# A change to a kernel

A Trainium2 kernel in raw Bass. Each change is traced through the code before it is run; then its result is given, and at the end why.

## The inputs

From the reference program:

~~~python
kernel_name = 'mk_conv_preact_d2_conv_nchw256_f6e5a5'
~~~

The reference program's inputs, by name, type and shape:

~~~text
x: float32 [1, 256, 96, 96]
L0_conv_Wq: float32 [256, 256]
L0_conv_bq: float32 [256]
L0_conv_Wk: float32 [256, 256]
L0_conv_bk: float32 [256]
L0_conv_Wv: float32 [256, 256]
L0_conv_bv: float32 [256]
L1_conv_Wc: float32 [256, 256]
L1_conv_bc: float32 [256]
L1_conv_Woff: float32 [4, 2, 256]
L1_conv_boff: float32 [4, 2]
L1_conv_Wwt: float32 [4, 256]
L1_conv_bwt: float32 [4]
~~~

## The kernel

This version passes the check below. Parts that the changes do not touch are left out, as marked.

~~~python
import itertools
from contextlib import ExitStack
import numpy as np
import concourse.bass as bass
from concourse import mybir
F32 = mybir.dt.float32
BF16 = mybir.dt.bfloat16
F32R = mybir.dt.float32r
U32 = mybir.dt.uint32
ALU = mybir.AluOpType
ACT = mybir.ActivationFunctionType
AX_X = mybir.AxisListType.X
ds = bass.ds
P = 128
C, H, W = 256, 96, 96
HW = H * W
CB = C // P
NT = HW // P
# ... lines 19 to 21 left out
HEADS = 4
NFLOW = 3 * HEADS
# ... lines 24 to 26 left out
CHUNK = 512
# ... lines 28 to 73 left out
        for to in range(3):
# ... lines 75 to 96 left out
def build(nc, x, WqT, bq, WvT, bv, WpT, bp, out):
# ... lines 98 to 102 left out
    with ExitStack() as ctx:
# ... lines 104 to 107 left out
        ps = ctx.enter_context(nc.psum_tensor("ps", [P, 8, CHUNK], F32))
        xs = sb("xs", [P, CB, HW])
        ident = sb("ident", [P, P])
# ... lines 111 to 138 left out
        with ExitStack() as c0:
# ... lines 140 to 160 left out
            with ExitStack() as c1:
# ... lines 162 to 213 left out
                with nc.Block(no_gpsimd_drain=True) as block:
                    @block.sync
                    def _(sp):
                        for t in range(CB):
                            first = 0
# ... lines 219 to 233 left out
                        sp.dma_start(column("eye3")[0:3, :], k_["ident"][0:3, 0:3]).then_inc(bq_landed, 16)
                        sp.dma_start(ident[:, :], k_["ident"]).then_inc(bq_landed, 16)
# ... lines 236 to 239 left out
                    def _(dve):
# ... lines 241 to 259 left out
                        def normalise(t):
# ... lines 261 to 271 left out
                            V.tensor_tensor(e, sq, var, ALU.add).then_inc(var_in, 1)
# ... lines 273 to 296 left out
                        V.tensor_tensor(column("bvp"), column("bvp"), ps[:, 7, 4:6], ALU.add).then_inc(bvp_ready, 1)
# ... lines 298 to 321 left out
                        def rounded(n, u):
                            dve.wait_ge(abs_free, n + (CB * NQ + 1))
                            dve.wait_ge(transposed, n + 1)
                            V.tensor_scalar(u_ring[u][:, :], t_ring[u][:, :], ROUND, -ROUND,
                                            ALU.add, ALU.add).then_inc(u_ready, 1)
# ... lines 327 to 339 left out
                    def _(pool):
# ... lines 341 to 362 left out
                        for t in range(CB):
                            pool.wait_ge(scale_ready, t + 1)
                            with pool.Fori(0, NQ // 2) as j:
                                for u in range(2):
# ... lines 367 to 370 left out
                                    nc.gpsimd.tensor_scalar(t_ring[u][:, :], a_ring[u][:, :], column("less_mn")[:, t:t + 1],
                                                            column("sc")[:, t:t + 1], ALU.add, ALU.mult).then_inc(abs_free, 1)
                    @block.scalar
                    def _(act):
                        S = nc.scalar
# ... lines 376 to 407 left out
                        def two_steps(t, pair):
                            nxt = (t, pair + 1) if pair + 1 < half else (t + 1, 0)
                            for u in range(2):
                                act.wait_ge(abs_free, t * NQ + 2 * pair + u + CB * NQ + 1)
# ... lines 412 to 421 left out
                    def _(pe):
                        T = nc.tensor
# ... lines 424 to 508 left out
                        for t in range(CB):
                            nothing(t, True)
                            with pe.Fori(0, FOURS - (t == CB - 1)) as j:
# ... lines 512 to 515 left out
            with ExitStack() as c3:
# ... lines 517 to 523 left out
                grid = sb0("grid", [P, NT, NFLOW])
# ... lines 525 to 580 left out
                    return c3.enter_context(nc.sbuf_tensor(name, shape, dt))
                QUAD = 4 * C
                FLOWS = slice(C, C + 2 * HEADS)
                HEADS_COLS = slice(C, NPROJ)
                PAIRS = NT // 2
                LAST = PAIRS - 1
                BY_HEAD = ((3, 3, 3, 2), (3, 3, 2, 2), (3, 3, 3, 3), (3, 3, 3, 3))
                def kind(t):
                    return t % 2 + (2 if t >= NT - 2 else 0)
                BY_POOL = (0, 0)
# ... lines 591 to 597 stand in the diff
                TURNS = []
                for t in range(NT + 1):
                    rest = [(t - 1, n) for n in range(HALF, ND[kind(t - 1)])] if t > 0 else []
                    first = [(t, n) for n in range(HALF)] if t < NT else []
                    both = itertools.zip_longest(rest, first)
                    TURNS.append([a for two in both for a in two if a is not None])
                PLACE = {a: i for i, a in enumerate(itertools.chain(*TURNS))}
                SIZES = [1, 3, 8] + [12] * 5
                MOST = max(SIZES)
                FIRST = [sum(SIZES[:g]) for g in range(len(SIZES))]
                assert sum(SIZES) == NT
                GROUP_OF = [g for g, n in enumerate(SIZES) for _ in range(n)]
                UP_FRONT = 3
                FLOWS_AHEAD = 20
                weights = sb3("weights", [P, NT, HEADS, 4])
                wsum = sb3("wsum", [P, NT])
                index = sb3("index", [P, NT, HEADS], U32)
# ... lines 615 to 618 left out
                part_sum = sb3("part_sum", [P, PARTS, C])
                parted = sem("parted")
                pos = sb3("pos", [P, MOST, NFLOW])
                low = sb3("low", [P, MOST, 2 * HEADS])
                base = sb3("base", [P, MOST, 2 * HEADS])
                off = sb3("off", [P, MOST, 2 * HEADS])
                row = sb3("row", [P, MOST, HEADS])
                tent = sb3("tent", [P, 2, MOST, 2 * HEADS])
                top = sb3("top", [P, MOST])
                expo = sb3("expo", [P, MOST, HEADS])
                total = sb3("total", [P, MOST])
                share = sb3("share", [P, MOST])
                wy = sb3("wy", [P, 2, MOST, HEADS])
                FEWER = (slice(0, 119), slice(119, P))
                ON_FEWER = range(4, LAST, 5)
                DIAGS = 4
                assert max(NP) < 8
                v_flat = v[:, :, :].rearrange("p c n -> p (c n)")
                places = [v_flat[:, i * QUAD:(i + 1) * QUAD] for i in range(CB * HW // QUAD)]
                places += [stage_all[:, i, :] for i in range(2)]
                RING = 4
                assert len(places) == DIAGS + RING * HEADS
                def place_of(t, k):
                    return DIAGS + t % RING * HEADS + k
                def use_of(t):
                    return t // RING + 1
                ROLLED = (FIRST[5] - FLOWS_AHEAD) // 2
                NO_FLOWS = (NT - FLOWS_AHEAD) // 2
                assert (ROLLED - FIRST[4] // 2 + FLOWS_AHEAD // 2) % (MOST // 2) == 0 and ROLLED % 2 == 0 and NO_FLOWS % 2 == 0
                ahead = [sb3(f"ahead{i}", [P, CB, 2 * P])[:, :, :] for i in range(2)]
                ahead_ready = sem("ahead_ready")
                diag = [[a[:, n * P:(n + 1) * P] for n in range(max(NP))] for a in places[:DIAGS]]
                diag_sum = [a[:, 7 * P:8 * P] for a in places[:DIAGS]]
                both_sums = [v_flat[:, 2 * u * QUAD:(2 * u + 2) * QUAD].rearrange("p (i n) -> p i n", i=2)[:, :, 7 * P:8 * P]
                             for u in range(DIAGS // 2)]
                sums = [wq[:, :, :], wvs[:, :, :]]
                sample = [pick_mask[:, :].rearrange("p (c n) -> p c n", c=CB), sb3("sample1", [P, CB, 2 * P])[:, :, :]]
# ... lines 656 to 669 left out
                flow_taken = sem("flow_taken")
# ... lines 671 to 676 left out
                weights_ready = sem("weights_ready")
                landed = {i: sem(f"landed{i}") for i in range(DIAGS, len(places))}
                added = sem("added")
                diag_ready = sem("diag_ready")
                sum_ready = sem("sum_ready")
                used = sem("used")
                joined = sem("joined")
                turned = sem("turned")
                sample_ready = sem("sample_ready")
# ... lines 686 to 693 stand in the diff
                    return PLACE[t, n] + 1
                def last_of_head(t, k):
                    return max(n for n, (head, _) in enumerate(ON_DVE[kind(t)]) if head == k)
                def diags_by(t):
                    return sum(NP[kind(i)] for i in range(t + 1))
                def used_by(t, k):
                    return t + 1
                with nc.Block(no_gpsimd_drain=True) as block:
                    @block.sync
                    def _(sp):
# ... lines 704 to 720 left out
                        for p in range(LAST):
                            sp.wait_ge(out_ready, p + 1)
                            here = slice(p * 2 * P, (p + 1) * 2 * P)
                            for rows in FEWER if p in ON_FEWER else (slice(0, P),):
                                sp.dma_start(out_c[rows, :, here], xs[rows, :, here]).then_inc(written, 16)
                        for i in range(2):
                            sp.wait_ge(out_ready, LAST + 1 + i)
                            here = slice((NT - 2 + i) * P, (NT - 1 + i) * P)
                            sp.dma_start(out_c[:, :, here], xs[:, :, here]).then_inc(written, 16)
                        sp.wait_ge(written, 16 * (PAIRS + 1 + len(ON_FEWER) * (len(FEWER) - 1)))
                    @block.gpsimd
                    def _(pool):
                        nc.gpsimd.memset(zeros, 0.0).then_inc(zeros_ready, 1)
                        def biased_grid():
                            pool.wait_ge(grid_landed, 32)
                            nc.gpsimd.tensor_scalar(bias_row[:, FLOWS], bias_row[:, FLOWS], W / (W - 1.0), 0.0, ALU.mult, ALU.add) \
                                .then_inc(bias_row_ready, 1)
                            pool.wait_ge(bias_row_ready, 1)
                            nc.gpsimd.tensor_tensor(grid[:, :, :], grid[:, :, :],
                                                    bias_row[:, None, HEADS_COLS].broadcast_to([P, NT, NFLOW]), ALU.add) \
                                .then_inc(grid_ready, 1)
                        for n in range(NCH + LAG):
# ... lines 743 to 751 left out
                            for cb in range(CB):
                                nc.gpsimd.tensor_tensor(xs[:, cb, here], xs[:, cb, here], v[:, cb, here], ALU.add) \
                                    .then_inc(x1_ready, 1)
                        for u in range(len(stored)):
                            pool.wait_ge(stored[u], 64 * (NCH // len(stored)))
                        pool.wait_ge(edges_stored, 32)
                        def begin_sum(t):
                            if t in FIRST:
                                pool.wait_ge(weights_ready, GROUP_OF[t] + 1)
# ... lines 761 to 767 stand in the diff
                        for t in range(NT):
                            if t in FIRST:
                                pool.wait_ge(index_ready, GROUP_OF[t] + 1)
                            for k in range(HEADS):
                                a = place_of(t, k)
                                if t >= RING:
                                    pool.wait_ge(added, added_by(t - RING, last_of_head(t - RING, k)))
                                    pool.wait_ge(used, used_by(t - RING, k))
                                nc.gpsimd.indirect_dma_start(places[a], None, table,
# ... lines 777 to 780 left out
                        for t in range(NT - POOL_LAG, NT):
                            begin_sum(t)
                    @block.vector
                    def _(dve):
# ... lines 785 to 789 left out
                        r = slice(2 * ROWS, STACK)
                        V.tensor_tensor(stack[r, :, :], both[r, :, :], stack[r, :, :].bitcast(F32), ALU.subtract) \
                            .then_inc(stack_ready, 1)
                        def square_sums(n):
                            for cb in range(CB):
# ... lines 795 to 797 left out
                                V.tensor_tensor(s2_ring[n % 2][cb][:, :], sq_ring[cb][:, :], ps[:, 2 * cb + 1, :],
                                                ALU.add).then_inc(s2_ready, 1)
# ... lines 800 to 824 left out
                        def product(n):
# ... lines 826 to 829 left out
                            V.scalar_tensor_tensor(v[:, :, columns(n)], both, 1.0, v[:, :, columns(n)],
                                                   ALU.add, ALU.mult).then_inc(y_ready, 1)
# ... lines 832 to 865 left out
                        V.tensor_tensor(column("e"), column("mean"), mv[:, 1, :], ALU.add).then_inc(var1_in, 1)
                        link(dve, V.tensor_scalar(column("mg"), ps[:, 0, 0:2], -1.0, None, ALU.mult))
                        for t in range(CB):
                            V.tensor_scalar(first_x[:, t, :], xs[:, t, 0:P], column("mg")[:, t:t + 1], None,
                                            ALU.add).then_inc(first_ready, 1)
                        dve.wait_ge(std1_out, 1)
                        link(dve, V.reciprocal(column("rstd1"), column("std")))
                        V.tensor_tensor(wps[:, :, HEADS_COLS], wp[:, :, HEADS_COLS],
                                        column("rstd1")[:, :, None].broadcast_to([P, CB, NFLOW]), ALU.mult).then_inc(wps_ready, 1)
# ... lines 875 to 881 left out
                        def locate(g):
                            n, t0 = SIZES[g], FIRST[g]
                            r = slice(0, n)
                            dve.wait_ge(flow_psum, t0 + n)
                            both = ps[:, flow_bank(g), 0:n * NFLOW].rearrange("p (t f) -> p t f", f=NFLOW)
                            V.tensor_tensor(pos[:, r, :], both, grid[:, t0:t0 + n, :], ALU.add).then_inc(flow_taken, 1)
                            dve.wait_ge(flow_taken, g + 1)
                            at = pos[:, r, 0:2 * HEADS]
                            below = mark(V.tensor_scalar(low[:, r, :], at, -0.5, 0.0, ALU.add, ALU.max))
                            dve.wait_ge(link_sem, below)
                            link(dve, V.tensor_scalar(base[:, r, :], low[:, r, :], W - 2.0, ROUND, ALU.min, ALU.add))
                            link(dve, V.tensor_scalar(low[:, r, :], base[:, r, :], 1.0, -ROUND, ALU.mult, ALU.add))
                            link(dve, V.scalar_tensor_tensor(row[:, r, :], pairs_of(low[:, r, :], 1), float(W),
                                                             pairs_of(low[:, r, :], 0), ALU.mult, ALU.add))
                            V.tensor_scalar(index[:, t0:t0 + n, :], row[:, r, :], float(W), None, ALU.add).then_inc(index_ready, 1)
                            V.tensor_tensor(off[:, r, :], low[:, r, :], at, ALU.subtract).then_inc(off_ready, 1)
                        def soften(g):
                            n = SIZES[g]
                            r = slice(0, n)
                            logit = pos[:, r, 2 * HEADS:NFLOW]
                            link(dve, V.tensor_reduce(top[:, r], logit, AX_X, ALU.max))
                            V.tensor_tensor(expo[:, r, :], logit, top[:, r, None].broadcast_to([P, n, HEADS]), ALU.subtract) \
                                .then_inc(expo_in, 1)
                        def weigh(g):
                            n, t0 = SIZES[g], FIRST[g]
                            r = slice(0, n)
                            dve.wait_ge(expo_out, g + 1)
                            link(dve, V.tensor_reduce(total[:, r], expo[:, r, :], AX_X, ALU.add))
                            link(dve, V.reciprocal(share[:, r], total[:, r]))
                            link(dve, V.tensor_tensor(expo[:, r, :], expo[:, r, :], share[:, r, None].broadcast_to([P, n, HEADS]),
# ... lines 912 to 921 left out
                            V.tensor_reduce(wsum[:, t0:t0 + n], weights[:, t0:t0 + n, :, :].rearrange("p t k q -> p t (k q)"),
                                            AX_X, ALU.add).then_inc(weights_ready, 1)
                        to_all = ps[:, 2, None, HEADS_COLS]
                        def shift(a, b):
                            return V.tensor_tensor(grid[:, a:b, :], to_all.broadcast_to([P, b - a, NFLOW]), grid[:, a:b, :], ALU.add)
# ... lines 927 to 930 left out
                        link(dve, shift(SIZES[0], up_front))
# ... lines 932 to 939 left out
                        soften(2)
                        weigh(2)
                        dve.wait_ge(bias_out, 2)
                        V.tensor_copy(bias[:, :], ps[:, 3, 0:C]).then_inc(bias_ready, 1)
                        link(dve, shift(up_front, NT))
                        def add(t, n):
                            p, i = t // 2, t % 2
                            mine = ON_DVE[kind(t)]
                            k, q = mine[n]
# ... lines 949 to 957 stand in the diff
                            if n == 0:
                                if p >= 1:
                                    dve.wait_ge(added, added_by(t - 2, ND[kind(t - 2)] - 1))
                                dve.wait_ge(parted, t + 1)
                                V.scalar_tensor_tensor(to, corner, weight, part_sum[:, t % PARTS, :], ALU.mult, ALU.add) \
                                    .then_inc(added, 1)
                            else:
# ... lines 965 to 1006 stand in the diff
                            V.tensor_tensor(here, ps[:, LAST_PROJECT[i], 0:2 * P].rearrange("p (c n) -> p c n", c=CB), here,
                                            ALU.add).then_inc(out_ready, 1)
                    @block.scalar
                    def _(act):
                        S = nc.scalar
                        def v_out(i):
                            chunk, bank = LATE_V[i]
                            act.wait_ge(late_v_psum, i + 1)
                            S.activation(v[:, 1, chunk * CHUNK:(chunk + 1) * CHUNK], ps[:, bank, :], ACT.Identity,
                                         bias=column("bvp")[:, 1:2]).then_inc(late_v_out, 1)
                        def square(n, cb):
# ... lines 1018 to 1020 left out
                            S.activation(sq_ring[cb][:, :], ps[:, 2 * cb, :], ACT.Square, scale=1.0 / HW)
                            S.activation(ps[:, 2 * cb + 1, :], ps[:, 2 * cb + 1, :], ACT.Square, scale=1.0 / HW) \
                                .then_inc(sq_ready, 1)
                        def root(n, cb):
                            act.wait_ge(s2_ready, 2 * n + cb + 1)
                            S.activation(s2_ring[n % 2][cb][:, :], s2_ring[n % 2][cb][:, :], ACT.Sqrt).then_inc(root_ready, 1)
                        def mask_out(r):
                            act.wait_ge(m_turned, r + 1)
                            S.copy(mask[0:SPLITS * BLOCKS, :], ps[0:SPLITS * BLOCKS, 5, 0:CHUNK // 2].bitcast(BF16)) \
                                .then_inc(mask_ready, 1)
                        def fill(n):
                            act.wait_ge(max_done, 2 * (n - 1) + 1)
                            S.copy(ps[:, 4, :], bias_q[:, :]).then_inc(bias_filled, 1)
                        def fill_second(n):
                            act.wait_ge(max_done, 2 * n)
                            S.copy(ps[:, 5, :], bias_q[:, :]).then_inc(second_filled, 1)
                        def leave(n, h):
# ... lines 1038 to 1040 left out
                            S.copy(stage[n % SLOTS][h].rearrange("p a c -> p (a c)"), ps[:, 6 + h, :]).then_inc(stage_ready, 1)
                        act.wait_ge(bias_psum, 1)
                        S.copy(bias_q[:, :], ps[:, 1, :]).then_inc(bias_kept, 1)
# ... lines 1044 to 1074 left out
                        S.activation(column("std"), ps[:, 3, 0:2], ACT.Sqrt, bias=column("eps")).then_inc(std1_out, 1)
                        def tents(g):
                            r = slice(0, SIZES[g])
# ... lines 1078 to 1080 left out
                            S.activation(tent[:, 0, r, :], off[:, r, :], ACT.Abs).then_inc(dist_ready, 1)
                            S.activation(tent[:, 1, r, :], off[:, r, :], ACT.Abs, bias=column("one")).then_inc(dist_ready, 1)
                            act.wait_ge(expo_in, g + 1)
                            S.activation(expo[:, r, :], expo[:, r, :], ACT.Exp).then_inc(expo_out, 1)
                            act.wait_ge(dist_ready, 2 * g + 2)
                            S.activation(tent[:, :, r, :], tent[:, :, r, :], ACT.Relu, scale=-1.0, bias=column("one")) \
                                .then_inc(tent_ready, 1)
                        def diags(t):
                            if t in FIRST:
                                act.wait_ge(weights_ready, GROUP_OF[t] + 1)
                            if t >= DIAGS:
                                act.wait_ge(used, used_by(t - DIAGS, HEADS - 1))
                            for n, (k, q) in enumerate(ON_PE[kind(t)]):
                                S.activation(diag[t % DIAGS][n], ident[:, :], ACT.Copy, scale=weights[:, t, k, q:q + 1]) \
                                    .then_inc(diag_ready, 1)
                        def diag_sums(t):
                            if t >= DIAGS:
                                act.wait_ge(projected, (t - DIAGS) // 2 + 1)
                            S.activation(diag_sum[t % DIAGS], ident[:, :], ACT.Copy, scale=wsum[:, t:t + 1]).then_inc(sum_ready, 1)
                        def keep(p):
# ... lines 1101 to 1107 stand in the diff
                            t = 2 * p + FLOWS_AHEAD
                            S.copy(ahead[p % 2], xs[:, :, t * P:(t + 2) * P]).then_inc(ahead_ready, 1)
                        for g in range(UP_FRONT):
                            tents(g)
                            if g < 2:
                                diags(g)
# ... lines 1114 to 1129 stand in the diff
                            act.wait_ge(turned, LAST + 1 + i)
                            if i == 0:
                                act.wait_ge(projected, LAST - 1)
                            S.copy(sample[LAST % 2][:, :, i * P:(i + 1) * P],
                                   ps[:, LAST_TURNED[i], 0:2 * P].rearrange("p (c n) -> p c n", c=CB)).then_inc(sample_ready, 1)
                    @block.tensor
                    def _(pe):
                        T = nc.tensor
                        def v_unit(i):
# ... lines 1139 to 1141 left out
                            for kb in range(CB):
                                m = T.matmul(ps[:, bank, :], wvs[:, kb, P:2 * P], xs[:, kb, chunk * CHUNK:(chunk + 1) * CHUNK],
                                             start=kb == 0, stop=kb == CB - 1)
                            m.then_inc(late_v_psum, 1)
                        def bias_rows(bank):
                            return T.matmul(ps[:, bank, :].rearrange("p (a c) -> p a c", a=2), ones[:, :],
                                            bqs[:, None, :].broadcast_to([P, 2, C]), start=True, stop=True)
                        def parts(n):
# ... lines 1150 to 1152 left out
                            for cb in range(CB):
                                if n >= 1:
                                    pe.wait_ge(s2_ready, 2 * (n - 1) + cb + 1)
                                for i in range(2):
                                    m = T.matmul(ps[:, 2 * cb + i, :], stack[:, i, cb * P:(cb + 1) * P], syn_ring[n % 2],
                                                 start=True, stop=True)
                                m.then_inc(parts_ready, 1)
                        def queries(n, h):
# ... lines 1161 to 1163 left out
                            elif h == 1 and no_mask_in(n):
# ... lines 1165 to 1169 left out
                            for i in range(2 * h, 2 * h + 2):
                                o = ps[:, 4 + h, (i % 2) * C:(i % 2 + 1) * C]
                                for kb in range(CB):
                                    m = T.matmul(o, s2_ring[n % 2][kb][:, i * P:(i + 1) * P], wq[:, kb, :], start=False,
                                                 stop=kb == CB - 1, skip_group_check=True)
                            m.then_inc(q_ready, 1)
                        def mask_turn(r):
                            pe.wait_ge(m_ready, r + 1)
                            o = ps[0:SPLITS * BLOCKS, 5, 0:CHUNK // 2].bitcast(BF16)
                            for i in range(TPC):
                                m = T.transpose(o[:, i * P:(i + 1) * P], m_p[:, i, :, :].rearrange("p s b -> p (s b)"), identb[:, :])
                            m.then_inc(m_turned, 1)
                        def spread(n):
# ... lines 1183 to 1185 left out
                            elif n >= 2:
                                pe.wait_ge(stage_ready, 2 * (n - 2) + 2)
                            elif n == 1:
                                pe.wait_ge(y_ready, 1)
                            elif n == 0:
                                pe.wait_ge(late_v_out, len(LATE_V))
                            T.matmul(ps[:, spread_bank(n), :], pick[:, n % 3, :], mask, start=True, stop=True).then_inc(mask_psum, 1)
                        def turn(n):
                            pe.wait_ge(x1_ready, 2 * n + 2)
                            for h in range(2):
# ... lines 1196 to 1199 left out
                                for a in range(2):
                                    for cb in range(CB):
                                        at = chunk_of(n) * CHUNK + (2 * h + a) * P
                                        m = T.transpose(ps[:, 6 + h, a * C + cb * P:a * C + (cb + 1) * P],
                                                        xs[:, cb, at:at + P], ident[:, :])
# ... lines 1205 to 1208 left out
                        for i in range(2):
                            m = T.matmul(ps[0:STACK, 4, i * C:(i + 1) * C], sel[:, i, :], coef[:, :], start=True, stop=True)
# ... lines 1211 to 1216 left out
                        for n in range(NCH):
# ... lines 1218 to 1221 left out
                            elif n < len(STEP_V):
# ... lines 1223 to 1239 left out
                        T.matmul(ps[:, 0, 0:2], group[:, :], column("mv").rearrange("p (t k) -> p k t", k=2)[:, 0, :],
                                 start=True, stop=True).then_inc(mean1_out, 1)
                        pe.wait_ge(var1_in, 1)
                        T.matmul(ps[:, 3, 0:2], group[:, :], column("e"), start=True, stop=True).then_inc(var1_out, 1)
                        def flow_of(tile, bank, place):
                            for kb in range(CB):
                                m = T.matmul(ps[:, bank, place], tile[:, kb, :], wps[:, kb, C:NPROJ], start=kb == 0, stop=kb == CB - 1)
                            m.then_inc(flow_psum, 1)
                        def flows(t):
                            g = GROUP_OF[t]
                            i = t - FIRST[g]
                            if i == 0 and g >= UP_FRONT:
                                if g == UP_FRONT:
                                    pe.wait_ge(stage_ready, 2 * NCH)
                                else:
                                    pe.wait_ge(flow_taken, g)
                            flow_of(xs[:, :, t * P:(t + 1) * P], flow_bank(g), slice(i * NFLOW, (i + 1) * NFLOW))
                        def broadcast_bias(cols, bank, row):
                            o = ps[:, bank, cols]
                            for kb in range(CB):
                                m = T.matmul(o, mg_wide[:, kb, :], wps[:, kb, cols], start=kb == 0, stop=kb == CB - 1 and not row)
                            if row:
                                m = T.matmul(o, ones_row[0:1, :], bias_row[0:1, cols], start=False, stop=True)
# ... lines 1263 to 1265 left out
                        for kb in range(CB):
                            m = T.matmul(ps[:, flow_bank(0), 0:NFLOW], first_x[:, kb, :], wps[:, kb, HEADS_COLS], start=kb == 0,
                                         stop=kb == CB - 1)
                        m.then_inc(flow_psum, 1)
                        pe.wait_ge(wide_ready, 1 + CB)
                        broadcast_bias(HEADS_COLS, 2, False)
                        pe.wait_ge(x1_ready, 2 * NCH)
                        for t in range(1, FIRST[UP_FRONT]):
                            flows(t)
                        pe.wait_ge(wps_ready, 1 + CB)
# ... lines 1276 to 1303 stand in the diff
                            if full:
                                pe.wait_ge(out_ready, at(1, -1))
                            pe.wait_ge(sum_ready, at(2, 2))
                            for cb in range(CB):
                                o = ps[:, PROJECT[u], cb * 2 * P:(cb + 1) * 2 * P]
                                for kb in range(CB):
                                    T.matmul(o, wps[:, kb, cb * P:(cb + 1) * P], sample[u][:, kb, :], start=kb == 0, stop=False)
                                m = T.matmul(o, bias[:, cb * P:(cb + 1) * P], both_sums[u], start=False, stop=True)
                            m.then_inc(projected, 1)
                        def pair(p):
                            return lambda a, b: a * p + b
# ... lines 1315 to 1323 stand in the diff
                            m.then_inc(turned, 1)
                        def last_project(i):
                            pe.wait_ge(sample_ready, LAST + 1 + i)
                            if i == 0:
                                pe.wait_ge(out_ready, LAST - 1)
                                pe.wait_ge(sum_ready, NT)
                            else:
                                pe.wait_ge(flow_taken, len(SIZES))
                            for cb in range(CB):
                                o = ps[:, LAST_PROJECT[i], cb * P:(cb + 1) * P]
                                for kb in range(CB):
                                    T.matmul(o, wps[:, kb, cb * P:(cb + 1) * P], sample[LAST % 2][:, kb, i * P:(i + 1) * P],
                                             start=kb == 0, stop=False)
                                m = T.matmul(o, bias[:, cb * P:(cb + 1) * P], diag_sum[(NT - 2 + i) % DIAGS], start=False, stop=True)
                            m.then_inc(projected, 1)
# ... lines 1339 to 1385 stand in the diff
                        last_transpose(1)
                        last_project(1)
def kernel(**inputs):
    import concourse.bacc as _bacc
    from concourse import mybir as _mybir
    from concourse.bass_utils import run_bass_kernel_spmd as _run
    g = {n: np.asarray(a) for n, a in inputs.items()}
    laid = {
        "x": g["x"],
        "WqT": g["L0_conv_Wq"].T, "bq": g["L0_conv_bq"],
        "WvT": g["L0_conv_Wv"].T, "bv": g["L0_conv_bv"].reshape(CB, P).T,
        "WpT": np.concatenate([g["L1_conv_Wc"], g["L1_conv_Woff"].reshape(2 * HEADS, C), g["L1_conv_Wwt"]]).T,
# ... lines 1398 to 1401 left out
    for name, a in laid.items():
        a = np.ascontiguousarray(a)
        arrays[f"in_{name}_dram"] = a
        args.append(nc.dram_tensor(f"in_{name}_dram", a.shape, _mybir.dt.from_np(a.dtype), kind="ExternalInput").ap())
    args.append(nc.dram_tensor("out_0_dram", (1, C, H, W), _mybir.dt.from_np(np.dtype("float32")),
                               kind="ExternalOutput").ap())
# ... lines 1408 to 1410 left out
~~~

## The check

Each version is built for the chip and then run in the instruction-level simulator with its race detector on. The run must end, and the outputs must be finite and agree with the reference within bounds. A version can fail by a data race, a semaphore race, a deadlock, NaN or inf, wrong values, a read of memory that it has not written, or a refusal by the build. The simulator fills memory that was never written with NaN and refuses most reads of bytes that still belong to an earlier tile. The race detector takes semaphore waits and drains, with what follows from them, as order. Queue order serves between TensorE's matmuls and transposes, except in the row-tile case below; on another engine it does not order a compute instruction's write after an earlier compute instruction's read, whatever the distance. It also counts as data races, when nothing orders them, two engines on one PSUM bank and 32-partition quadrant, reads included; two matmuls from different row tiles of one tiling mode into one bank and quadrant; and two Pool instructions in which different Q7 cores both read or both write the same 16 partitions, the cores being counted from each operand's start partition. A wait on an engine's compute instruction covers its earlier compute instructions. Most reads of SBUF or PSUM bytes last written under another tensor's name are refused, padding included.

## Change 1, to the kernel above

~~~diff
--- before.py
+++ after.py
@@ -591,7 +591,7 @@
                 ON_DVE = [[(k, q) for k in range(HEADS) for q in range(n[k]) if (k, q) != BY_POOL] for n in BY_HEAD]
                 ON_PE = [[(k, q) for k in range(HEADS) for q in range(n[k], 4)] for n in BY_HEAD]
                 POOL_LAG = 1
-                PARTS = 4
+                PARTS = 6
                 ND = [len(mine) for mine in ON_DVE]
                 NP = [len(mine) for mine in ON_PE]
                 HALF = 5
@@ -686,8 +686,8 @@
                 projected = sem("projected")
                 out_ready = sem("out_ready")
                 written = sem("written")
-                PE_SUM, DVE_SUM, TURNED, PROJECT = (0, 1), 2, (3, 4), (5, 6)
-                LAST_TURNED, LAST_PROJECT = (TURNED[LAST % 2], PE_SUM[0]), (PROJECT[LAST % 2], 7)
+                PE_SUM, DVE_SUM, TURNED, PROJECT = (0, 1, 4), 2, 3, (5, 6)
+                LAST_TURNED, LAST_PROJECT = (PE_SUM[(LAST - 2) % 3], PE_SUM[(LAST - 1) % 3]), (PROJECT[LAST % 2], 7)
                 def flow_bank(g):
                     return (1, 4, 5)[g] if g < UP_FRONT else 7
                 def added_by(t, n):
@@ -761,7 +761,7 @@
                             k, q = BY_POOL
                             pool.wait_ge(landed[place_of(t, k)], 16 * use_of(t))
                             if t >= PARTS:
-                                pool.wait_ge(added, added_by(t - PARTS, 0))
+                                pool.wait_ge(joined, (t - PARTS) // 2 + 1)
                             nc.gpsimd.tensor_scalar(part_sum[:, t % PARTS, :], places[place_of(t, k)][:, q * C:(q + 1) * C],
                                                     weights[:, t, k, q:q + 1], 0.0, ALU.mult, ALU.add).then_inc(parted, 1)
                             pool.wait_ge(parted, t + 1)
@@ -949,9 +949,7 @@
                             if n == 0 or mine[n - 1][0] != k:
                                 dve.wait_ge(landed[place_of(t, k)], 16 * use_of(t))
                             if n == len(mine) - 1:
-                                if p >= 2:
-                                    dve.wait_ge(turned, p - 1)
-                                to = sums[p % 2][:, i, :]
+                                to = part_sum[:, t % PARTS, :]
                             else:
                                 to = ps[:, DVE_SUM, i * C:(i + 1) * C]
                             corner, weight = places[place_of(t, k)][:, q * C:(q + 1) * C], weights[:, t, k, q:q + 1]
@@ -965,42 +963,53 @@
                                 dve.wait_ge(added, added_by(t, n - 1))
                                 V.scalar_tensor_tensor(to, corner, weight, ps[:, DVE_SUM, i * C:(i + 1) * C],
                                                        ALU.mult, ALU.add).then_inc(added, 1)
-                        def join(t):
-                            p, i = t // 2, t % 2
+                        def join(p):
+                            dve.wait_ge(used, used_by(2 * p + 1, HEADS - 1))
+                            dve.wait_ge(added, added_by(2 * p + 1, ND[kind(2 * p + 1)] - 1))
+                            if p >= 2:
+                                dve.wait_ge(turned, p - 1)
+                            a = 2 * p % PARTS
+                            V.tensor_tensor(sums[p % 2].rearrange("p i c -> p (i c)"), ps[:, PE_SUM[p % 3], :],
+                                            part_sum[:, a:a + 2, :].rearrange("p i c -> p (i c)"), ALU.add).then_inc(joined, 1)
+                        def last_join(i):
+                            t = NT - 2 + i
                             dve.wait_ge(used, used_by(t, HEADS - 1))
                             dve.wait_ge(added, added_by(t, ND[kind(t)] - 1))
-                            V.tensor_tensor(sums[p % 2][:, i, :], ps[:, PE_SUM[i], 0:C], sums[p % 2][:, i, :], ALU.add) \
-                                .then_inc(joined, 1)
+                            if i == 0:
+                                dve.wait_ge(turned, LAST - 1)
+                            V.tensor_tensor(sums[LAST % 2][:, i, :], ps[:, PE_SUM[LAST % 3], i * C:(i + 1) * C],
+                                            part_sum[:, t % PARTS, :], ALU.add).then_inc(joined, 1)
                         def result(p):
                             dve.wait_ge(projected, p + 1)
                             here = xs[:, :, p * 2 * P:(p + 1) * 2 * P]
                             V.tensor_tensor(here, ps[:, PROJECT[p % 2], :].rearrange("p (c n) -> p c n", c=CB), here,
                                             ALU.add).then_inc(out_ready, 1)
                         for p in range(PAIRS):
+                            for a in TURNS[2 * p]:
+                                add(*a)
+                            if p == LAST:
+                                join(LAST - 1)
+                            if p >= 5:
+                                result(p - 5)
                             for g in range(UP_FRONT, len(SIZES)):
                                 if max(FIRST[g] // 2 - 4, 0) == p:
                                     locate(g)
                                     soften(g)
-                            for a in TURNS[2 * p]:
-                                add(*a)
-                            if p >= 1:
-                                join(2 * p - 1)
-                            if p == LAST:
-                                result(p - 3)
                             for g in range(UP_FRONT, len(SIZES)):
                                 if FIRST[g] // 2 - 3 == p:
                                     weigh(g)
                             for a in TURNS[2 * p + 1]:
                                 add(*a)
-                            join(2 * p)
                             if p == LAST:
-                                result(p - 2)
-                            elif p >= 3:
-                                result(p - 3)
+                                last_join(0)
+                                result(LAST - 4)
+                            elif p >= 1:
+                                join(p - 1)
                         for a in TURNS[NT]:
                             add(*a)
-                        join(NT - 1)
-                        result(LAST - 1)
+                        last_join(1)
+                        for p in range(LAST - 3, LAST):
+                            result(p)
                         for i in range(2):
                             dve.wait_ge(projected, LAST + 1 + i)
                             here = xs[:, :, (NT - 2 + i) * P:(NT - 1 + i) * P]
@@ -1101,7 +1110,7 @@
                             act.wait_ge(turned, p + 1)
                             if p >= 2:
                                 act.wait_ge(projected, p - 1)
-                            S.copy(sample[p % 2].rearrange("p c n -> p (c n)"), ps[:, TURNED[p % 2], :]).then_inc(sample_ready, 1)
+                            S.copy(sample[p % 2].rearrange("p c n -> p (c n)"), ps[:, TURNED, :]).then_inc(sample_ready, 1)
                         def fetch(p):
                             if p - 2 >= ROLLED:
                                 act.wait_ge(flow_psum, 2 * (p - 1) + FLOWS_AHEAD)
@@ -1114,16 +1123,20 @@
                         for p in range(PAIRS):
                             if ROLLED <= p + 1 < NO_FLOWS:
                                 fetch(p + 1)
+                            if p + 1 < PAIRS:
+                                for t in range(2 * p + 2, 2 * p + 4):
+                                    diags(t)
                             for g in range(UP_FRONT, len(SIZES)):
                                 if max(FIRST[g] // 2 - 4, 0) == p:
                                     tents(g)
-                            if p + 1 < PAIRS:
-                                for t in range(2 * p + 2, 2 * p + 4):
-                                    diags(t)
-                            if p >= 1:
-                                keep(p - 1)
-                                for t in range(2 * p - 2, 2 * p):
+                            if p >= 3:
+                                keep(p - 3)
+                                for t in range(2 * p - 6, 2 * p - 4):
                                     diag_sums(t)
+                        for p in range(LAST - 2, LAST):
+                            for t in range(2 * p, 2 * p + 2):
+                                diag_sums(t)
+                            keep(p)
                         for t in range(NT - 2, NT):
                             diag_sums(t)
                         for i in range(2):
@@ -1276,28 +1289,28 @@
                         pe.wait_ge(bias_row_ready, 1)
                         broadcast_bias(slice(0, C), 3, True)
                         NP_PAIR = NP[0] + NP[1]
-                        def combine(at, u, i, of=(0, 1), first=False):
+                        def combine(at, u, b, i, of=(0, 1), first=False):
                             mine = ON_PE[of[i]]
                             pe.wait_ge(diag_ready, at(NP_PAIR, sum(NP[o] for o in of[:i + 1])))
-                            if not first:
-                                pe.wait_ge(joined, at(2, i - 1))
+                            if i == 0 and not first:
+                                pe.wait_ge(joined, at(1, -2))
                             for n, (k, q) in enumerate(mine):
                                 a = place_of(2 * u + i, k)
                                 if n == 0 or mine[n - 1][0] != k:
                                     pe.wait_ge(landed[a], at(8, 16 - 8 * u))
-                                m = T.matmul(ps[:, PE_SUM[i], 0:C], diag[2 * u + i][n], places[a][:, q * C:(q + 1) * C],
+                                m = T.matmul(ps[:, PE_SUM[b], i * C:(i + 1) * C], diag[2 * u + i][n], places[a][:, q * C:(q + 1) * C],
                                              start=n == 0, stop=n == len(mine) - 1)
                                 if n == len(mine) - 1 or mine[n + 1][0] != k:
                                     if k == HEADS - 1:
                                         m.then_inc(used, 1)
                         def transpose(at, u, full=True):
-                            pe.wait_ge(joined, at(2, 2))
+                            pe.wait_ge(joined, at(1, 1))
                             if full:
-                                pe.wait_ge(sample_ready, at(1, -1))
+                                pe.wait_ge(sample_ready, at(1, 0))
                             for i in range(2):
                                 for cb in range(CB):
                                     a = cb * 2 * P + i * P
-                                    m = T.transpose(ps[:, TURNED[u], a:a + P], sums[u][:, i, cb * P:(cb + 1) * P], ident[:, :])
+                                    m = T.transpose(ps[:, TURNED, a:a + P], sums[u][:, i, cb * P:(cb + 1) * P], ident[:, :])
                             m.then_inc(turned, 1)
                         def project(at, u, full=True):
                             pe.wait_ge(sample_ready, at(1, 1))
@@ -1315,9 +1328,7 @@
                         def back(at, n):
                             return lambda a, b: at(a, b - a * n)
                         def last_transpose(i):
-                            pe.wait_ge(joined, NT - 1 + i)
-                            if i == 0:
-                                pe.wait_ge(sample_ready, LAST - 1)
+                            pe.wait_ge(joined, LAST + 1 + i)
                             for cb in range(CB):
                                 m = T.transpose(ps[:, LAST_TURNED[i], cb * P:(cb + 1) * P], sums[LAST % 2][:, i, cb * P:(cb + 1) * P],
                                                 ident[:, :])
@@ -1339,47 +1350,45 @@
                         def block_loop(n):
                             engine = mybir.EngineType.PE
                             return nc.Fori(0, n, engines=bass.OrderedEngineSet([engine]), head_slot={engine: 0})
-                        def one_pair(at, u, make_flows, p=None):
-                            early_on = p is not None and p < 5
-                            combine(at, u, 0, first=p == 0)
-                            if p == 3:
+                        def one_pair(at, u, b, make_flows, p=None):
+                            combine(at, u, b, 0, first=p is not None and p < 3)
+                            if p == 4:
                                 pe.wait_ge(bias_ready, 1)
-                            if p is None or p >= 3:
-                                project(back(at, 3), 1 - u, full=not early_on)
-                            combine(at, u, 1, first=p == 0)
+                            if p is None or p >= 4:
+                                project(back(at, 4), u, full=p is None or p >= 6)
+                            combine(at, u, b, 1)
                             make_flows()
-                            if p is None or p >= 1:
-                                transpose(back(at, 1), 1 - u, full=not (p is not None and p < 3))
+                            if p is None or p >= 2:
+                                transpose(back(at, 2), u, full=p is None or p >= 3)
                         flowed = FIRST[UP_FRONT]
                         for p in range(ROLLED):
                             more_flows = range(flowed, flowed + 6 if p < 2 else 2 * p + FLOWS_AHEAD + 2)
-                            one_pair(pair(p), p % 2, lambda: [flows(t) for t in more_flows], p)
+                            one_pair(pair(p), p % 2, p % 3, lambda: [flows(t) for t in more_flows], p)
                             flowed = more_flows.stop
                         with block_loop((NO_FLOWS - ROLLED) // (MOST // 2)) as turn_of_group:
-                            with pe.Fori(0, MOST // 4) as two:
-                                for u in range(2):
-                                    def at(a, b):
-                                        return turn_of_group * (a * MOST // 2) + two * (2 * a) + (a * (ROLLED + u) + b)
-                                    def later_flows():
-                                        if u == 0:
-                                            pe.wait_ge(flow_taken, turn_of_group + 5)
-                                        pe.wait_ge(ahead_ready, at(1, 1 - ROLLED))
-                                        for i in range(2):
-                                            flow_of(ahead[u][:, :, i * P:(i + 1) * P], flow_bank(5),
-                                                    ds(two * (4 * NFLOW) + (2 * u + i) * NFLOW, NFLOW))
-                                    one_pair(at, u, later_flows)
-                        with block_loop((LAST - 1 - NO_FLOWS) // 2) as two:
-                            for u in range(2):
+                            for n in range(MOST // 2):
+                                u = n % 2
                                 def at(a, b):
-                                    return two * (2 * a) + (a * (NO_FLOWS + u) + b)
-                                one_pair(at, u, lambda: None)
+                                    return turn_of_group * (a * MOST // 2) + (a * (ROLLED + n) + b)
+                                def later_flows():
+                                    if n == 0:
+                                        pe.wait_ge(flow_taken, turn_of_group + 5)
+                                    pe.wait_ge(ahead_ready, at(1, 1 - ROLLED))
+                                    for i in range(2):
+                                        flow_of(ahead[u][:, :, i * P:(i + 1) * P], flow_bank(5),
+                                                slice((2 * n + i) * NFLOW, (2 * n + i + 1) * NFLOW))
+                                one_pair(at, u, (ROLLED + n) % 3, later_flows)
+                        for p in range(NO_FLOWS, LAST - 1):
+                            one_pair(pair(p), p % 2, p % 3, lambda: None)
                         now = pair(LAST - 1)
-                        one_pair(now, 0, lambda: project(back(now, 2), 0))
+                        one_pair(now, 0, (LAST - 1) % 3, lambda: project(back(now, 3), 1))
                         now = pair(LAST)
-                        combine(now, 1, 0, (2, 3))
+                        combine(now, 1, LAST % 3, 0, (2, 3))
+                        transpose(back(now, 2), 1)
+                        project(back(now, 3), 0)
+                        combine(now, 1, LAST % 3, 1, (2, 3))
                         project(back(now, 2), 1)
                         transpose(back(now, 1), 0)
-                        combine(now, 1, 1, (2, 3))
                         last_transpose(0)
                         project(back(now, 1), 0)
                         last_project(0)
~~~

### Trace

1. Hunks in diff order.
- `PARTS` 4→6: `part_sum` grows by 2 KiB per partition.
- Banks: `PE_SUM` becomes (0, 1, 4) indexed by pair, `TURNED` is bank 3 alone, and `LAST_TURNED` is re-derived.
- Pool `begin_sum` waits on `joined` instead of `added`.
- DVE `add`: the last corner goes to `part_sum`, and its `turned` wait is removed.
- `join` covers one pair; `last_join(i)` is new; the DVE main loop is reordered.
- ACT: `keep` reads bank 3; `keep`/`diag_sums` lag three pairs; `diags` moves ahead of `tents`.
- PE: `combine`, `transpose`, `last_transpose` and `one_pair` get new banks, lags and waits; loops are partly unrolled, and the tail is reordered.

2. Constants: NT = 72, PAIRS = 36, LAST = 35, FIRST = 0,1,4,12,24,36,48,60, ROLLED = 8, NO_FLOWS = 26. The block loop runs 18 // 6 = 3 turns of 6 pairs. Since 6 is a multiple of both 2 and 3, the static `n % 2` and `(ROLLED + n) % 3` select the right buffers on every turn. Pairs 26..33 are unrolled, then 34 and 35 follow.

3. Does `part_sum` get overwritten early? Tile t uses slot t % 6. Pool waits `joined >= (t - 6) // 2 + 1`: t = 6 needs 1 (pair 0 joined), t = 71 needs 33 (pair 32, tiles 64 and 65, slot 65 % 6 = 5). The first add reads the slot after `parted >= t + 1`; the last writes it after the `added` chain; `join` reads it after `added`. Each reuse is ordered. Pool writes each slot before its first read.

4. Can that wait deadlock? `join(q)` follows TURNS[2q+3] on DVE, which needs `parted` for tile 2q+3. Pool needs only `joined >= q - 1` for that tile, namely pair q-2, already past. No cycle.

5. Are the `sums` buffers safe? `join(p)` waits `turned >= p - 1`, hence the transpose of pair p-2. PE transposes p-2 at the end of `one_pair(p)` after `joined >= p - 1`, and that join needs nothing from iteration p. This closes for p = 2, a middle pair 20 and pair 34.

6. Bank 4 at the start: `flow_bank(1)` is 4, read by `locate(1)`. Pair 2 writes it first, with `first=True` and no `joined` wait. Its `diag_ready` wait covers `diags(4)`, which waits `weights_ready >= 3`; `weigh(2)` is behind `locate(1)` on DVE. Ordered. Bank 3 held the bias: the transpose of pair 0 waits `joined >= 1`, and that join stands after `V.tensor_copy(bias[:, :], ps[:, 3, 0:C])`. Ordered too.

7. Steady banks: `combine` for pair p waits `joined` at(1, -2) = p-2, so pair p-3, the last user of its bank, is joined. Bank 3: the transpose of p-2 waits `sample_ready >= p - 2`, which is `keep(p-3)`. PROJECT: pair p-4 waits `out_ready >= p - 5`, which is `result(p-6)`, the previous user. These hold at p = 8 and p = 33. In an ordinary pair `join(p)` waits `used_by(2p+1)`, so both halves of the bank are finished before DVE reads it.

8. The last pair differs. Pair 35 uses `PE_SUM[35 % 3]` = bank 4 for both tiles: tile 70 in columns 0:256, tile 71 in 256:512. DVE reads by tile:
`dve.wait_ge(used, used_by(t, HEADS - 1))` with t = 70 gives `used >= 71`, satisfied when PE finishes tile 70. Then `ps[:, PE_SUM[LAST % 3], i * C:(i + 1) * C]` reads bank 4. On PE, `combine(now, 1, LAST % 3, 1, (2, 3))` writes bank 4 for tile 71. Does anything order these two?

9. Is the write held until the read? In `combine` the `joined` wait stands under `if i == 0 and not first`, so i = 1 waits only `diag_ready` and `landed`. `diags(71)` waits `used >= 68`; gather 71 waits `added`/`used` of tile 67; neither involves `last_join(0)`. Earlier PE waits: `transpose` of pair 33 needs `joined >= 34` and `sample_ready >= 33`; `project` of pair 32 needs `sample_ready >= 33`, `out_ready >= 31` and `sum_ready >= 66`. `out_ready` 31 is `result(30)`, issued before TURNS[71] and therefore before `last_join(0)`. `joined` 34 is pair 33. None reaches 36, the count that `last_join(0)` makes.

10. Is the read held until the write finishes? `last_join(0)` waits `used >= 71`, `added` for tile 70, and `turned >= 34`. The 34th transpose group is pair 33, issued on PE before combine 71. The preceding DVE adds of tile 71 wait on gathers and `parted`, not on PE work for tile 71. So this direction is open also.

11. Both touch bank 4 on all four quadrants. Disjoint columns do not help: the Trainium skill's PSUM page states that a TensorE write and a VectorE read on one bank and quadrant collide even at disjoint columns, and must be guarded by bank and quadrant. The old code put tiles 70 and 71 in different banks, `PE_SUM[i]`.

12. Tail for deadlock: `keep(32)` needs `turned >= 33` and `projected >= 31`, met by iteration 34. `project` of 33 needs `out_ready >= 32`, from `result(31)` after `last_join(0)`. `last_transpose(0)` needs `joined >= 36`. `project` of 34 needs `out_ready >= 33`, from `result(32)` after `last_join(1)`, whose `used >= 72` precedes it on PE. `last_project(0)` needs `sum_ready >= 72`, whose `diag_sums(70)` needs `projected >= 34`, given by pair 33. All resolve. `last_transpose` into banks 0 and 1 follows the joins of pairs 33 and 34.

13. The operands remain float32 tensor operations with one PSUM input, and no out-of-range slice appears. The remaining fault is the unordered pair in bank 4 between `last_join(0)` and combine of tile 71. It rests on missing order in both directions, so a detector based on waits should flag it, and no earlier failure shows. The forecast is a data race through a PSUM bank conflict.

Verdict before the run: it fails with a data race (chance of passing: 6 in 100).

### Result

The version failed with a data race.

~~~text
PsumBankConflict: PSUM bank conflict (core 0): DVE READ(ps) and the earlier PE WRITE(ps) both use PSUM bank 4, partitions 0-31, and nothing orders them: the earlier instruction is PE instruction #1711 and engine DVE is only synchronized with PE instructions through #1701.
Prior Instruction I-8972 :  PE Matmult wait:S[landed19]>=288 out=[dt.float32@ps_set+2304:[[4096, 128], [1, 256]]] in=[dt.float32@stage_set+1792:[[3072, 128], [1, 256]], dt.float32@v_set+3456:[[18432, 128], [1, 128]]] start_tensor_calc=False stop_tensor_calc=True tile_size=(128, 128) tile_position=(0, 0)  update:S[used]++1
Current Instruction I-6059 : DVE TensorTensor wait:S[turned]>=34 out=[dt.float32@wvs_set:[[512, 128], [1, 256]]] in=[dt.float32@ps_set+2048:[[4096, 128], [1, 256]], dt.float32@part_sum_set+1024:[[1536, 128], [1, 256]]] op=AluOpType.add  update:S[joined]++1
~~~

## Trying a fix

Steps 8 to 11 found this fault: I-6059 is `last_join(0)` reading bank 4 at `ps_set+2048`, and I-8972, PE #1711, is tile 71's matmul at `ps_set+2304`. DVE knows PE only through #1701. A PE wait for `joined` 36 before tile 71 supplies the order.

~~~diff
--- before.py
+++ after.py
@@ -1387,4 +1387,5 @@
                         transpose(back(now, 2), 1)
                         project(back(now, 3), 0)
+                        pe.wait_ge(joined, LAST + 1)
                         combine(now, 1, LAST % 3, 1, (2, 3))
                         project(back(now, 2), 1)
~~~

Pairs 0 to 34 make 35 increments of `joined`, so 36 is `last_join(0)`, and tile 71's matmuls follow its read. That join needs `used` 71, tile 70's adds and `turned` 34, all obtainable before the new wait; `result(30)` needs only `projected` 31. `last_join(1)` waits for `used` 72. The risk left is a tail fault that this one hid; the banks and counts of the last transposes and projections recount cleanly. Chance of passing: 92 in 100.

The patched version passed the check.

The run confirms the order: the `joined` wait for 36 puts tile 71's matmuls after `last_join(0)`'s read. It cures the fault (the patched version was not run on a chip) and keeps the rest of change 1. Given up is the overlap of those matmuls with that join, and with the DVE adds queued before it. A `used >= 72` wait in `last_join(0)` would order the pair the other way; it was not tried.

## Why change 1 failed

The rule comes from the check and the Trainium skill's PSUM page: two engines must be ordered per bank and quadrant, disjoint columns included. Results on a chip can be harmed: that page measures an error and wrong reads when such accesses overlap (this kernel not run there). Before change 1, `PE_SUM[i]` gave the two last tiles separate banks, so a join by tile needed no wait against the other tile.

The trace in hindsight. Steps 8 to 11 decided it, in both directions.

Step 4 is false in one instance: "`join(q)` follows TURNS[2q+3] on DVE". For q = 34 the call `join(LAST - 1)` stands after `TURNS[2 * p]` with p = 35, that is TURNS[70], before TURNS[71]. The conclusion is unharmed, since tile 71 on Pool needs only `joined >= 33`.

Step 6 rested on left-out lines for the place of `locate(1)`. The patched version keeps the `part_sum` waits, lags and bank 3 use that steps 3 to 7 closed, and its pass shows no fault there under the check.

To carry over. When a change puts two separately consumed accumulators into one PSUM bank and 32-partition quadrant, check that each half's reader waits for the other half's writer on another engine or holds it back, above all in a tail that still reads by halves; between two engines disjoint columns give no protection.
